# A change to a kernel

A Trainium2 kernel in raw Bass. Each change is traced through the code before it is run; then its result is given, and at the end why.

## The inputs

From the reference program:

~~~python
kernel_name = 'mk_xattn_ffn_d2_seqx_r4_72b4b3'
~~~

The reference program's inputs, by name, type and shape:

~~~text
x: float32 [8, 256, 256]
ctx_1024: float32 [8, 256, 256]
fside_Bx16xSxS2_0: float32 [8, 16, 256, 256]
mask_Bx1xSxS2_ik1: int32 [8, 1, 256, 256]
L0_xattn_W: float32 [256, 256]
L0_xattn_b: float32 [256]
L0_ffn_weight: float32 [256, 256]
L1_xattn_Wq: float32 [256, 256]
L1_xattn_Wk: float32 [256, 256]
L1_xattn_Wv: float32 [256, 256]
L1_xattn_Wo: float32 [256, 256]
L1_xattn_W1: float32 [1024, 256]
L1_xattn_b1: float32 [1024]
L1_xattn_W2: float32 [256, 1024]
L1_xattn_b2: float32 [256]
L1_xattn_g1: float32 [256]
L1_xattn_be1: float32 [256]
L1_xattn_g2: float32 [256]
L1_xattn_be2: float32 [256]
L1_ffn_Wr: float32 [256, 8]
L1_ffn_W1: float32 [8, 256, 1024]
L1_ffn_b1: float32 [8, 1024]
L1_ffn_W2: float32 [8, 1024, 256]
L1_ffn_b2: float32 [8, 256]
~~~

## The kernel

This version passes the check below. Parts that the changes do not touch are left out, as marked.

~~~python
from contextlib import ExitStack
import numpy as np
import concourse.bass as bass
from concourse import mybir
ALU = mybir.AluOpType
ACT = mybir.ActivationFunctionType
AX_X = mybir.AxisListType.X
F32 = mybir.dt.float32
F32R = mybir.dt.float32r
BF16 = mybir.dt.bfloat16
FP16 = mybir.dt.float16
I32 = mybir.dt.int32
U32 = mybir.dt.uint32
P = 128
NB, SEQ, D = 8, 256, 256
H, DK = 16, 16
QT = SEQ // P
DC = D // P
FF = 1024
FC = FF // P
NTILE = NB * QT
E = 8
CAP = max(4, -(-NB * SEQ * 2 // E))
ST = CAP // P
PAIRS = H // 2
# ... lines 26 to 33 left out
A, C = "A", "C"
# ... lines 35 to 37 left out
def seg_a(b):
    return Segment(A, b, 0 if isinstance(b, int) and b == 0 else b * 32 - 16)
def seg_c(b):
    return Segment(C, b, 240 if isinstance(b, int) and b == NB - 1 else b * 32 + 32)
def wait(eng, sem, value):
    if not (isinstance(value, int) and value <= 0):
        eng.wait_ge(sem, value)
def build(nc, a, out):
    with ExitStack() as ctx:
# ... lines 47 to 52 left out
        normed_dram = nc.dram_tensor("normed_dram", [NB * SEQ, D], F32).ap()
# ... lines 54 to 59 left out
        logits = sb("logits", [P, NTILE, E])
# ... lines 61 to 64 left out
        cols = sb("cols", [P, 2 * DC + FC])
# ... lines 66 to 81 left out
        b1e = sb("b1e", [P, E, FC])
# ... lines 83 to 85 left out
        bias_t = [lay(f"bias_t{i}", [P, H, SEQ]) for i in range(QT)]
        ctxT = {k: lay(f"ctxT_{k}", [P, DC, SEQ]) for k in (A, C)}
        v_raw = {k: lay(f"v_raw_{k}", [P, QT, D]) for k in (A, C)}
        v_rest = lay("v_rest", [P, QT, D])
        v_parts = {k: lay(f"v_parts_{k}", [P, QT, H, VW], BF16) for k in (A, C)}
        mask_int = lay("mask_int", [P, QT, SEQ], I32)
        mask_add = lay("mask_add", [P, QT, SEQ])
        part_h, part_l = lay("part_h", [P, DC, SEQ], F32R), lay("part_l", [P, DC, SEQ], F32R)
        q_stack, k_stack = {}, {}
        q_stack[A], k_stack[A] = (lay(f"{n}_stack_A", [P, DC, 4, SEQ], F32R) for n in "qk")
        neg = lay("neg", [P, 4, 2, SEQ])
        probs = lay("probs", [P, 2, 2, SEQ])
# ... lines 98 to 103 left out
        nrmT = lay("nrmT", [P, DC, SEQ])
        attnT = nrmT
        nrmT_c = lay("nrmT_c", [P, DC, SEQ])
# ... lines 107 to 110 left out
        hidT = lay("hidT", [P, FC, SEQ])
        q_rnd = lay("q_rnd", [P, QT, D])
        q_int = lay("q_int", [P, QT, D], BF16)
        q_intT = lay("q_intT", [P, DC, SEQ], BF16)
# ... lines 115 to 123 left out
        w_2 = lay("w_2", [P, FC, D])
# ... lines 125 to 135 left out
        q_stack[C], k_stack[C] = (lay(f"{n}_stack_C", [P, DC, 4, SEQ], F32R) for n in "qk")
# ... lines 137 to 166 left out
        hid_h, hid_l = sb("hid_h", [P, FC, CAP], F32R), sb("hid_l", [P, FC, CAP], F32R)
        w1e = sb("w1e", [P, DC, FF])
        w1_h, w1_l = sb("w1_h", [P, DC, FF], F32R), sb("w1_l", [P, DC, FF], F32R)
        w2e = sb("w2e", [P, FC, D])
        w2_h, w2_l = sb("w2_h", [P, FC, D], F32R), sb("w2_l", [P, FC, D], F32R)
# ... lines 172 to 177 left out
        ps_m = [psum(f"ps_m{i}") for i in range(2)]
# ... lines 179 to 186 left out
        pv_done = sem("pv_done")
# ... lines 188 to 197 left out
        sems = {n: sem(n) for n in (
# ... lines 199 to 203 left out
            "k_out", "v_out", "v_copied", "vc_step", "vc_ready",
            "xc_T", "xc_T_copied", "q_out", "xq_kept",
            "oc_T", "oc_T_copied", "wo_out", "y_ready", "yb_ready",
            "z_T", "z_T_copied", "f1_out", "gelu_done", "f2_out", "yf_ready",
            "aff_step", "x3_ready", "xr_T", "xr_T_copied", "logit_out", "logit_ready",
# ... lines 209 to 215 left out
        S = sems
# ... lines 217 to 221 left out
        def pe_transposes(bank, src, idn, last_sem):
            for c in range(DC):
                for t in range(QT):
                    ins = nc.tensor.matmul(bank[:, (c * QT + t) * P:(c * QT + t + 1) * P],
# ... lines 226 to 228 left out
        def pe_token_major(bank, actT, weight, last_sem):
            for t in range(QT):
                for c in range(DC):
                    ins = nc.tensor.matmul(bank[:, t * D:(t + 1) * D], actT[:, c, t * P:(t + 1) * P],
                                           weight[:, c, :], start=(c == 0), stop=(c == DC - 1))
            ins.then_inc(last_sem, 1)
        def pe_feature_major(bank, actT, weight, last_sem):
            for o in range(DC):
                for c in range(DC):
                    ins = nc.tensor.matmul(bank[:, o * SEQ:(o + 1) * SEQ], weight[:, c, o * P:(o + 1) * P],
                                           actT[:, c, :], start=(c == 0), stop=(c == DC - 1))
            ins.then_inc(last_sem, 1)
        def stack_number(kind, b):
            if kind == A:
                return b * 2 if isinstance(b, int) and b < 2 else b * 4 - 2
            return 30 if isinstance(b, int) and b == NB - 1 else b * 4 + 4
        def wait_stacked(eng, n, steps):
            wait(eng, S["stack_out_ac"], n * 2 + (steps + 1) // 2)
            wait(eng, S["stack_out_ve"], n * 2 + steps // 2)
        def pe_stack(pe, n, j, which, bank):
            if j == 0:
                wait(pe, S["part_l"], n + 1)
            r = slice(2 * DK * j, 2 * DK * (j + 1))
            first = 0 if which == "q" else 2
            for c in range(DC):
                for i, part in enumerate((part_h, part_l)):
                    ins = nc.tensor.matmul(bank[:, c * SEQ:(c + 1) * SEQ], select[r, first + i, :], part[r, c, :],
                                           start=(i == 0), stop=(i == 1))
            ins.then_inc(S["stack_fill"], 1)
        def unit_heads(u):
            quad, par = divmod(u % PAIRS, 2)
            return [4 * quad + par, 4 * quad + 2 + par]
        def pe_scores(pe, seg, u):
            g = seg.base + u
            qt = u // PAIRS
            if u == 0:
                wait_stacked(pe, stack_number(seg.kind, seg.b) + 1, 4)
            wait(pe, neg_ready, g - 1)
            for i, h in enumerate(unit_heads(u)):
                c, j = divmod(h // 2, 4)
                r = slice(4 * DK * (h % 2), 4 * DK * (h % 2 + 1))
                ins = nc.tensor.matmul(ps_s[u % 2][:, i * SEQ:(i + 1) * SEQ],
                                       q_stack[seg.kind][r, c, j, qt * P:(qt + 1) * P],
                                       k_stack[seg.kind][r, c, j, :], start=True, stop=True)
# ... lines 273 to 283 left out
        def pe_values(pe, seg, u):
            g = seg.base + u
            half = u % PAIRS // 4
            wait(pe, hi_ready, g + 1)
            wait(pe, lo_ready, g + 1)
            if u == 0:
                wait(pe, S["va_ready"] if seg.kind == A else S["vc_ready"], seg.b + 1)
            if u % 4 == 0:
                wait(pe, o_copied, half_base(seg) + u // 4 - 1)
            for i, h in enumerate(unit_heads(u)):
                col = h % 8 * VW
                n = 0
                for kb in range(QT):
                    for part in (p_hi, p_lo):
                        ins = nc.tensor.matmul(ps_o[half][:, col:col + VW],
# ... lines 299 to 302 left out
            ins.then_inc(pv_done, 1)
        def pe_side1(pe, s, b, prepare, finish):
            f = b - 1
            if prepare:
                nk, nq = stack_number(C, b), stack_number(C, b) + 1
                if s == 0:
                    wait(pe, ld["ctxT_C"], b * 16 + 16)
# ... lines 310 to 341 stand in the diff
                    wait(pe, S["oc_T_copied"], f + 1)
                    pe_token_major(ps_m[0], attnT, w_o, S["wo_out"])
# ... lines 344 to 387 stand in the diff
                            ins = nc.tensor.matmul(ps_m[1][:, t * E:(t + 1) * E], nrmT_c[:, c, t * P:(t + 1) * P],
                                                   w_r[:, c, :], start=(c == 0), stop=(c == DC - 1))
                    ins.then_inc(S["logit_out"], 1)
            if rest:
                if s == 4:
                    if isinstance(b, int) and b < 0:
# ... lines 394 to 396 left out
                    wait(pe, S["v_copied"], b + 1)
# ... lines 398 to 412 left out
                            ins = nc.tensor.matmul(ps_m0_bf16(c * QT + t), q_int[:, t, c * P:(c + 1) * P],
                                                   ident_b[:, :], start=True, stop=True, is_transpose=True)
                    ins.then_inc(S["q_int_T"], 1)
                if s == 12:
                    wait(pe, S["q_int_T_copied"], r + 1)
                    pe_token_major(ps_m[0], q_intT, w_b_ternT, S["tern_out"])
# ... lines 419 to 425 stand in the diff
                    pe_stack(pe, nk, 0, "k", ps_m[1])
                if s in (4, 5, 6):
                    wait_stacked(pe, nk, s - 3)
                    pe_stack(pe, nk, s - 3, "k", ps_m[1])
                if s == 7:
# ... lines 431 to 441 stand in the diff
            wait_apart(ve, *([ready] if ready else []))
            for t in range(QT):
                ins = nc.vector.bn_stats(st6[k][:, t, :], src(t))
            ins.then_inc(ln_bn[k], 1)
            wait_apart(ve, (ln_bn[k], b + 1))
            for t in range(QT):
                ins = nc.vector.bn_aggr(mv[k][:, t, :], st6[k][:, t, :])
            ins.then_inc(ln_stats[k], 1)
        nrm_used = {"A": S["qa_T"], "B": S["hb_T"], "C": S["xc_T"], "F": S["z_T"], "G": S["x3_ready"],
# ... lines 451 to 460 left out
        def xpair(b):
            return x_all[:, bass.ds(2 * b, 2), :]
        def ve_neg_scores(ve, seg, u):
            g = seg.base + u
            qt = u // PAIRS
            ready = []
            if u == 0 and seg.kind == A:
                ready = [(S["mask_ready"], seg.b + 1)]
            if u % PAIRS == 0 and seg.kind == C:
                ready = [(ld[f"bias{qt}"], seg.b * 16 + 16)]
            wait_apart(ve, (scores_ready, g + 1), (exp_ready, g - 3), *ready)
            for i, h in enumerate(unit_heads(u)):
                add = mask_add[:, qt, :] if seg.kind == A else bias_t[qt][:, h, :]
                ins = nc.vector.tensor_tensor_reduce(neg[:, u % 4, i, :], ps_s[u % 2][:, i * SEQ:(i + 1) * SEQ], add,
                                                     -1.0, 3.0e38, ALU.add, ALU.min, neg_max[:, u % 4, i:i + 1])
            ins.then_inc(neg_ready, 1)
        def ve_low_part(ve, seg, u):
            g = seg.base + u
            wait(ve, hi_ready, g + 1)
            wait(ve, pv_done, g - 3)
# ... lines 481 to 487 left out
        def ve_stack_copy(ve, n, j, stack, bank):
            wait(ve, S["stack_fill"], n * 4 + j + 1)
            nc.vector.tensor_copy(stack[:, :, j, :], bank[:, :].rearrange("p (c q) -> p c q", c=DC)
                                  ).then_inc(S["stack_out_ve"], 1)
        def ve_side1(ve, s, b, prepare, finish):
            f = b - 1
            if prepare:
# ... lines 495 to 506 stand in the diff
                    wait(ve, S["xq_kept"], b)
                    ve_ln_apply(ve, "C", b, xtile(b))
            if finish:
                if s == 4:
                    wait(ve, S["wo_out"], f + 1)
                    wait(ve, S["xq_kept"], f + 1)
                    wait(ve, S["yb_ready"], f)
                    nc.vector.tensor_tensor(y_attn[:, :, :], ps_m[0][:, :].rearrange("p (t d) -> p t d", t=QT),
                                            xq_res[:, :, :], ALU.add).then_inc(S["y_ready"], 1)
# ... lines 516 to 541 stand in the diff
                    wait(ve, S["x_biased"], r + 1)
                    nc.vector.tensor_tensor(xpair(r), ps_m[0][:, :].rearrange("p (t d) -> p t d", t=QT),
                                            xpair(r), ALU.add).then_inc(S["x1_ready"], 1)
                    ve_ln_stats(ve, "B", r, xtile(r), (S["x1_ready"], r + 1))
                if s == 6:
                    ve_ln_apply(ve, "B", r, xtile(r))
                if s == 9:
# ... lines 549 to 573 left out
                    for t in range(QT):
                        ins = nc.vector.scalar_tensor_tensor(y_quant[:, t, :], ps_m[0][:, t * D:(t + 1) * D],
                                                             q_scale[:, t:t + 1], w_b_row[:, :], ALU.mult, ALU.mult)
                    ins.then_inc(S["yq_ready"], 1)
            if prepare:
                nk, nq = stack_number(A, p), stack_number(A, p) + 1
                if s in (4, 6):
# ... lines 581 to 592 stand in the diff
            nc.vector.reciprocal(o_inv[:, i, :, :], o_raw[:, i, :, 3 * DK:VW]).then_inc(o_inv_ready, 1)
        def ac_exp(ac, seg, u):
            g = seg.base + u
            wait(ac, neg_ready, g + 1)
            wait(ac, pt_ready, g - 1)
            for i in range(2):
                ins = nc.scalar.activation(probs[:, u % 2, i, :], neg[:, u % 4, i, :], ACT.Exp,
                                           bias=neg_max[:, u % 4, i:i + 1], scale=-1.0)
            ins.then_inc(exp_ready, 1)
        def ac_high_part(ac, seg, u):
            g = seg.base + u
            wait(ac, pt_ready, g + 1)
            wait(ac, pv_done, g - 3)
# ... lines 606 to 610 left out
        def ac_stack_copy(ac, n, j, stack, bank):
            wait(ac, S["stack_fill"], n * 4 + j + 1)
            nc.scalar.copy(stack[:, :, j, :], bank[:, :].rearrange("p (c q) -> p c q", c=DC)
                           ).then_inc(S["stack_out_ac"], 1)
        def ac_side1(ac, s, b, prepare, finish):
            f = b - 1
            if prepare:
                nk, nq = stack_number(C, b), stack_number(C, b) + 1
# ... lines 619 to 637 stand in the diff
                    nc.scalar.copy(attnT[:, :, :].rearrange("p c q -> p (c q)"), ps_m[0][:, :]).then_inc(S["oc_T_copied"], 1)
                if s == 6:
                    wait(ac, S["z_T"], f + 1)
                    for c in range(DC):
# ... lines 642 to 657 stand in the diff
                if s == 4:
                    wait(ac, S["oa_T"], r + 1)
                    nc.scalar.copy(attnT[:, :, :].rearrange("p c q -> p (c q)"), ps_m[0][:, :]).then_inc(S["oa_T_copied"], 1)
                if s == 7:
                    wait(ac, S["hb_T"], r + 1)
                    nc.scalar.copy(nrmT[:, :, :].rearrange("p c q -> p (c q)"), ps_m[0][:, :]).then_inc(S["hb_T_copied"], 1)
                if s == 11:
                    wait(ac, S["q_int_T"], r + 1)
                    nc.scalar.copy(q_intT[:, :, :].rearrange("p c q -> p (c q)"), ps_m[0][:, 0:256].bitcast(BF16)
                                   ).then_inc(S["q_int_T_copied"], 1)
            if prepare:
                nk, nq = stack_number(A, p), stack_number(A, p) + 1
                if s == 2:
                    wait(ac, ld["ctxT_A"], p * 16 + 16)
                    ac_part_high(ac, nk, ctxT[A][:, :, :].rearrange("p c q -> p (c q)"), 1.0)
                if s in (3, 5):
                    ac_stack_copy(ac, nk, s - 3, k_stack[A], ps_m[1])
# ... lines 675 to 682 stand in the diff
            nc.scalar.copy(o_raw[:, i, :, :].rearrange("p h v -> p (h v)"), ps_o[i][:, 0:8 * VW]).then_inc(o_copied, 1)
        def po_rstd(po, k, b):
            wait_apart(po, (ln_stats[k], b + 1))
            nc.gpsimd.tensor_scalar(var_eps[k][:, :], mv[k][:, :, 1], EPS, None, ALU.add).then_inc(ln_eps[k], 1)
            wait(po, ln_eps[k], b + 1)
            nc.gpsimd.tensor_tensor(rstd[k][:, :], var_eps[k][:, :], half_neg[:, :], ALU.pow).then_inc(ln_rstd[k], 1)
        def po_split_values(po, k, b, ready, step_sem, ready_sem):
            raw = v_raw[k][:, :, :].rearrange("p t (h d) -> p t h d", h=H)
            rest = v_rest[:, :, :].rearrange("p t (h d) -> p t h d", h=H)
            part = [v_parts[k][:, :, :, n * DK:(n + 1) * DK] for n in range(3)]
            wait_apart(po, *ready)
            for t in range(QT):
                ins = nc.gpsimd.tensor_copy(part[0][:, t], raw[:, t])
            ins.then_inc(step_sem, 1)
            wait(po, step_sem, 4 * b + 1)
            for t in range(QT):
                ins = nc.gpsimd.tensor_tensor(rest[:, t], raw[:, t], part[0][:, t], ALU.subtract)
            ins.then_inc(step_sem, 1)
            wait_apart(po, (step_sem, 4 * b + 2))
            for t in range(QT):
                ins = nc.gpsimd.tensor_copy(part[1][:, t], rest[:, t])
            ins.then_inc(step_sem, 1)
            wait(po, step_sem, 4 * b + 3)
            for t in range(QT):
                ins = nc.gpsimd.tensor_tensor(raw[:, t], rest[:, t], part[1][:, t], ALU.subtract)
            ins.then_inc(step_sem, 1)
            wait_apart(po, (step_sem, 4 * b + 4))
            for t in range(QT):
                ins = nc.gpsimd.tensor_copy(part[2][:, t], raw[:, t])
            ins.then_inc(ready_sem, 1)
        def po_side1(po, s, b, prepare, finish):
            f = b - 1
# ... lines 715 to 736 stand in the diff
                    wait(po, S["aff_step"], 2 * f + 1)
                    nc.gpsimd.tensor_tensor(nrm["G"][:, :, :], nrm["G"][:, :, :], rows[:, 3:4, :].to_broadcast([P, QT, D]),
# ... lines 739 to 748 stand in the diff
                if s == 13:
                    wait(po, S["yq_ready"], r + 1)
                    nc.gpsimd.tensor_tensor(xpair(r), xpair(r), y_quant[:, :, :], ALU.add).then_inc(S["x2_ready"], 1)
            if prepare:
                if s == 2:
# ... lines 754 to 768 stand in the diff
        def po_o_normalise(po, half, kind, b, j):
            qt, i = divmod(j, 2)
            wait(po, o_copied, half + 1)
            nc.gpsimd.tensor_tensor(o_sum[:, i, :, :], o_raw[:, i, :, 0:DK], o_raw[:, i, :, DK:2 * DK],
                                    ALU.add).then_inc(o_add1, 1)
            wait(po, o_add1, half + 1)
            nc.gpsimd.tensor_tensor(o_sum[:, i, :, :], o_sum[:, i, :, :], o_raw[:, i, :, 2 * DK:3 * DK],
                                    ALU.add).then_inc(o_add2, 1)
            wait(po, o_add2, half + 1)
            wait(po, o_inv_ready, half + 1)
            if j == 0 and kind == A:
                wait(po, S["oc_T"], b - 1)
            if j == 0 and kind == C:
# ... lines 782 to 784 left out
            dst = attn[:, qt, i * P:(i + 1) * P].rearrange("p (h d) -> p h d", h=8)
# ... lines 786 to 795 left out
        def seg_c_units(b):
            if isinstance(b, int):
                return 0 if b < 0 else seg_c(b).base + UNITS
            return b * 32 + 48
        def half_base(seg):
            return S_half_a(seg.b) if seg.kind == A else S_half_c(seg.b)
# ... lines 802 to 839 left out
        def ve_seg(ve, main, prev, ahead, nxt, side):
# ... lines 841 to 848 left out
            walk(main, prev, ahead, nxt, first, slot, lambda pv: None,
                 lambda half, seg, j, units: ve_o_inverse(ve, half, j % 2), side)
        def ac_seg(ac, main, prev, ahead, nxt, side):
# ... lines 852 to 856 left out
            walk(main, prev, ahead, nxt, lambda m: ac_exp(ac, m, 0), slot, lambda pv: None,
                 lambda half, seg, j, units: ac_o_copy(ac, half, j % 2, units), side)
        def po_seg(po, main, prev, ahead, nxt, side):
            walk(main, prev, ahead, nxt, lambda m: None, lambda *x: None, lambda pv: None,
                 lambda half, seg, j, units: po_o_normalise(po, half, seg.kind, seg.b, j), side)
        def layers(eng, engine_seg, side1, side2):
            def iteration(b, finish=True, last_a=False):
                nxt_a = None if last_a else seg_a(b + 2)
                engine_seg(eng, seg_a(b + 1), seg_c(b - 1) if finish else None, finish, seg_c(b),
                           lambda s: side1(eng, s, b, True, finish))
                engine_seg(eng, seg_c(b), seg_a(b + 1), True, nxt_a,
                           lambda s: side2(eng, s, b, True, not last_a, finish))
# ... lines 869 to 872 left out
            iteration(0, finish=False)
            with eng.Fori(1, NB - 2) as b:
                iteration(b)
            iteration(NB - 2, last_a=True)
# ... lines 877 to 912 left out
        def po_start(po):
            nc.gpsimd.memset(half_neg[:, :], -0.5).then_inc(S["const_done"], 1)
            for k in (A, C):
# ... lines 916 to 928 left out
        def ve_route(ve):
# ... lines 930 to 935 left out
            ve.wait_ge(S["logit_ready"], NB)
            step(nc.vector.tensor_reduce(rt_max[:, :, :], logits[:, :, :], AX_X, ALU.max))
            step(nc.vector.tensor_tensor(rt_shift[:, :, :], logits[:, :, :], every_expert(rt_max), ALU.subtract))
# ... lines 939 to 958 left out
        def ve_threshold(ve):
            nc.vector.memset(counts[:, 0, :], float(CAP)).then_inc(S["rank_step"], 1)
            ve.wait_ge(S["rank_step"], 1)
            with ve.Fori(0, ROUNDS) as n:
                nc.vector.tensor_tensor(cand[:, :, :, :].rearrange("p k o e -> p k (o e)").bitcast(I32),
                                        cur[:, :, :].bitcast(I32).to_broadcast([P, 4, E]),
                                        bits[:, bass.ds(n, 1), :].rearrange("p o (k e) -> p (o k) e", k=4),
# ... lines 966 to 988 left out
        def pe_ranks(flags, last_sem):
            nc.tensor.matmul(ps_m[1][:, 0:P], upper_b[:, :], tok(flags), start=True, stop=False)
            for t in range(NTILE - 1):
                rest = NTILE - 1 - t
                ins = nc.tensor.matmul(ps_m[1][:, (t + 1) * E:P].rearrange("p (t e) -> p t e", e=E), ones_b[:, :],
                                       flags[:, t:t + 1, :].to_broadcast([P, rest, E]),
                                       start=False, stop=(rest == 1))
# ... lines 996 to 1025 left out
        def ve_onehot(ve, e):
            wait(ve, S["comp_out"], e)
            for t in range(NTILE):
                ins = nc.vector.tensor_scalar(onehot[:, t, :], iota[:, :], slot[:, t, bass.ds(e, 1)], None, ALU.is_equal)
# ... lines 1030 to 1051 left out
        def ve_expert(ve, e, par, more, more_onehot):
            for hc in range(FC):
                wait(ve, S["act_done"], e * FC + hc + 1)
                if hc == 0:
                    wait(ve, S["w2_out"], 2 * e)
                nc.vector.tensor_copy(hid_h[:, hc, :], hid_e[:, hc % 4, :]).then_inc(S["hid_step"], 1)
                wait(ve, S["hid_step"], e * FC + hc + 1)
                nc.vector.tensor_tensor(hid_l[:, hc, :], hid_e[:, hc % 4, :], hid_h[:, hc, :].bitcast(F32),
                                        ALU.subtract).then_inc(S["hid_ready"], 1)
                if more and hc == 4:
# ... lines 1062 to 1064 left out
            for i in range(2):
                wait(ve, S["w2_out"], 2 * e + i + 1)
                wait(ve, S["y_gated"], 2 * e)
                nc.vector.tensor_tensor(y_e[:, 2 * i:2 * i + 2, :], ps_o[i][:, :].rearrange("p (s d) -> p s d", s=2),
                                        b2e[:, bass.ds(e, 1), :].to_broadcast([P, 2, D]), ALU.add
# ... lines 1070 to 1072 left out
        def pe_compact(pe, e):
            wait(pe, S["onehot_ready"], e + 1)
            wait(pe, S["comp_copied"], e)
            for st in range(ST):
                for t in range(NTILE):
                    ins = nc.tensor.matmul(ps_c[:, st * 8:st * 8 + 5], onehot[:, t, st * P:(st + 1) * P],
                                           info[:, t, bass.ds(e, 1), :].rearrange("p o c -> p (o c)"),
# ... lines 1080 to 1089 left out
        def pe_expert(pe, e, more):
            wait(pe, S["xT_ready"], e + 1)
            wait(pe, S["w1_lo"], e + 1)
            for hc in range(FC):
                wait(pe, S["act_done"], e * FC + max(hc - 2, 0))
                cols_h = slice(hc * P, (hc + 1) * P)
                n = 0
                for c in range(DC):
                    for w, xT in ((w1_h, xT_h), (w1_h, xT_l), (w1_l, xT_h)):
                        ins = nc.tensor.matmul(ps_h[hc % 3][:, :], w[:, c, cols_h], xT[:, c, :],
# ... lines 1100 to 1102 left out
                if hc == 1 and more:
                    pe_compact(pe, e + 1)
            wait(pe, S["w2_lo"], e + 1)
            for i in range(2):
# ... lines 1107 to 1109 left out
                for st in (2 * i, 2 * i + 1):
                    n = 0
                    for hc in range(FC):
                        if st == 0:
                            wait(pe, S["hid_ready"], e * FC + hc + 1)
                        for hid, w in ((hid_h, w2_h), (hid_h, w2_l), (hid_l, w2_h)):
                            ins = nc.tensor.matmul(ps_o[i][:, (st % 2) * D:(st % 2 + 1) * D],
                                                   hid[:, hc, st * P:(st + 1) * P], w[:, hc, :],
                                                   start=(n == 0), stop=(n == 3 * FC - 1))
# ... lines 1119 to 1125 left out
        def ac_high_w1(ac, e, parts):
            for n in parts:
                half = slice((n % 2) * 512, (n % 2 + 1) * 512)
                nc.scalar.copy(w1_h[:, n // 2, half], w1e[:, n // 2, half]).then_inc(S["w1_hi"], 1)
# ... lines 1130 to 1135 left out
        def ac_expert(ac, e, par, more):
            for hc in range(FC):
                wait(ac, S["w1_out"], e * FC + hc + 1)
                wait(ac, S["hid_ready"], e * FC + max(hc - 3, 0))
                nc.scalar.activation(hid_e[:, hc % 4, :], ps_h[hc % 3][:, :], ACT.Gelu,
                                     bias=b1e[:, bass.ds(e, 1), hc:hc + 1].rearrange("p o c -> p (o c)")
                                     ).then_inc(S["act_done"], 1)
                if hc < 4:
                    if hc == 0:
                        wait(ac, ld["w2e"], 16 * e + 16)
                        wait(ac, S["w2_out"], 2 * e)
                    ac_high_w2(ac, e, hc)
# ... lines 1148 to 1159 left out
        def po_gather(po, e, par):
            wait_apart(po, (S["idx_ready"], e + 1), (S["xg_T"], e))
            for st in range(ST):
                nc.gpsimd.indirect_dma_start(xg[:, st, :], None, normed_dram,
                                             bass.IndirectOffsetOnAxis(ap=idx[par][:, st:st + 1], axis=0)
                                             ).then_inc(S["gathered"], 16)
        def po_low_w1(po, e):
            for n in range(4):
                half = slice((n % 2) * 512, (n % 2 + 1) * 512)
                wait(po, S["w1_hi"], 4 * e + n + 1)
                ins = nc.gpsimd.tensor_tensor(w1_l[:, n // 2, half], w1e[:, n // 2, half],
                                              w1_h[:, n // 2, half].bitcast(F32), ALU.subtract)
# ... lines 1172 to 1178 left out
        def po_scatter(po, e, par):
            for st in range(ST):
                wait_apart(po, (S["y_gated"], 2 * e + st // 2 + 1), (S["scattered"], e * ST * 16))
                nc.gpsimd.indirect_dma_start(out, bass.IndirectOffsetOnAxis(ap=idx[par][:, st:st + 1], axis=0),
# ... lines 1183 to 1203 left out
        def _(sp):
            def load_a(b):
                if not (isinstance(b, int) and b == 0):
                    wait(sp, S["part_l"], stack_number(A, b - 1) + 1)
                sp.dma_start(ctxT[A][:, :, :], a["ctxT"][b]).then_inc(ld["ctxT_A"], 16)
            def load_va_mask(b):
# ... lines 1210 to 1212 left out
                sp.dma_start(v_raw[A][:, :, :], a["ctx"][b]).then_inc(ld["v_A"], 16)
            def load_c(b):
                wait(sp, S["v_out"], b)
                sp.dma_start(ctxT[C][:, :, :], a["ctxT"][b]).then_inc(ld["ctxT_C"], 16)
            def load_bias(b, qt):
                if not (isinstance(b, int) and b == 0):
                    wait(sp, neg_ready, seg_c(b - 1).base + PAIRS * (qt + 1))
                sp.dma_start(bias_t[qt][:, :, :], a["bias"][b][:, qt]).then_inc(ld[f"bias{qt}"], 16)
# ... lines 1221 to 1226 left out
            load_a(0)
# ... lines 1228 to 1234 left out
            for dst, src in ((w_a, "w_a"), (had, "had"), (w_k, "w_k"), (w_v, "w_v"), (w_q, "w_q"),
                             (w_o, "w_o"), (w_1, "w_1"), (w_2, "w_2"), (w_r, "w_r")):
# ... lines 1237 to 1239 left out
            load_va_mask(1)
            load_c(0)
            for qt in range(QT):
                load_bias(0, qt)
            load_a(1)
            for dst, src, n in ((moe_f32, "moe_f32", 2), (bits, "bits", 3), (b1e, "b1e", 3)):
                sp.dma_start(dst[:, :] if n == 2 else dst[:, :, :], a[src]).then_inc(ld["moe_const"], 16)
            def iteration(b, finish=True, last_a=False):
                if not last_a:
                    load_va_mask(b + 2)
                load_c(b + 1)
                if finish:
                    store(b - 1)
                if not last_a:
                    load_a(b + 2)
                for qt in range(QT):
                    load_bias(b + 1, qt)
            iteration(0, finish=False)
            with sp.Fori(1, NB - 2) as b:
                iteration(b)
            iteration(NB - 2, last_a=True)
            store(NB - 2)
            store(NB - 1)
            sp.wait_ge(S["logit_ready"], NB)
            sp.dma_start(w1e[:, :, :], a["w1e"][0]).then_inc(ld["w1e"], 16)
            sp.dma_start(w2e[:, :, :], a["w2e"][0]).then_inc(ld["w2e"], 16)
# ... lines 1266 to 1278 left out
        def _(pe):
            pe.wait_ge(ld["const"], 16 * N_CONST)
            pe_start(pe)
            layers(pe, pe_seg, pe_side1, pe_side2)
# ... lines 1283 to 1289 left out
        def _(ve):
            ve.wait_ge(ld["const"], 16 * N_CONST)
            ve_start(ve)
            layers(ve, ve_seg, ve_side1, ve_side2)
# ... lines 1294 to 1299 left out
        def _(ac):
            ac.wait_ge(ld["const"], 16 * N_CONST)
            ac_start(ac)
            layers(ac, ac_seg, ac_side1, ac_side2)
# ... lines 1304 to 1306 left out
        def _(po):
            po.wait_ge(ld["const"], 16 * N_CONST)
            po_start(po)
            layers(po, po_seg, po_side1, po_side2)
# ... lines 1311 to 1315 left out
def kernel(**inputs):
# ... lines 1317 to 1324 left out
    arrays = {
# ... lines 1326 to 1334 left out
        "w_1": i["L1_xattn_W1"].T, "w_2": i["L1_xattn_W2"].T, "w_r": i["L1_ffn_Wr"],
        "w1e": i["L1_ffn_W1"], "w2e": i["L1_ffn_W2"],
        "b1e": i["L1_ffn_b1"].reshape(E, FC, P).transpose(2, 0, 1),
        "b2e": i["L1_ffn_b2"],
        "rows": np.stack([i["L0_xattn_b"], i["L1_xattn_b2"], i["L1_xattn_g2"], i["L1_xattn_be2"]]),
        "cols": np.concatenate([i["L1_xattn_g1"].reshape(DC, P).T,
                                i["L1_xattn_be1"].reshape(DC, P).T, i["L1_xattn_b1"].reshape(FC, P).T], 1),
# ... lines 1342 to 1352 left out
    out = nc.dram_tensor("out", [NB * SEQ, D], F32, kind="ExternalOutput").ap()
# ... lines 1354 to 1359 left out
    for k in ("w_a", "had", "w_b", "w_q", "w_k", "w_v", "w_o", "w_1", "w_2", "w_r"):
# ... lines 1361 to 1365 left out
    return r.results[0]["out"].reshape(NB, SEQ, D)
# ... lines 1367 to 1371 left out
~~~

## The check

Each version is built for the chip and then run in the instruction-level simulator with its race detector on. The run must end, and the outputs must be finite and agree with the reference within bounds. A version can fail by a data race, a semaphore race, a deadlock, NaN or inf, wrong values, a read of memory that it has not written, or a refusal by the build. The simulator fills memory that was never written with NaN and refuses most reads of bytes that still belong to an earlier tile.

## Change 1, to the kernel above

~~~diff
--- before.py
+++ after.py
@@ -310,32 +310,33 @@
                     wait(pe, S["logit_ready"], b - 1)
                     wait_stacked(pe, nk - 1, 4)
                     pe_feature_major(ps_m[1], ctxT[C], w_k, S["k_out"])
+                if s in (1, 2, 3, 4):
+                    wait_stacked(pe, nk, s - 1)
+                    pe_stack(pe, nk, s - 1, "k", ps_m[1])
+                if s == 1:
                     wait(pe, S["yq_ready"], b + 1)
                     pe_token_major(ps_m[0], ctxT[C], w_v, S["v_out"])
-                if s == 1:
-                    pe_stack(pe, nk, 0, "k", ps_m[1])
-                    wait(pe, S["v_copied"], b + 1)
-                    pe_stack(pe, nk, 1, "k", ps_m[0])
-                if s == 2:
-                    wait_stacked(pe, nk, 2)
-                    pe_stack(pe, nk, 2, "k", ps_m[1])
-                    pe_stack(pe, nk, 3, "k", ps_m[0])
-                if s == 3:
+                if s == 5:
                     wait(pe, ln_done["C"], b + 1)
                     wait_stacked(pe, nk, 4)
                     pe_transposes(ps_m[1], nrm["C"], ident, S["xc_T"])
-                if s == 4:
+                if s == 6:
                     wait(pe, S["xc_T_copied"], b + 1)
                     pe_feature_major(ps_m[1], nrmT_c, w_q, S["q_out"])
-                if s == 5:
+                if s == 7:
                     pe_stack(pe, nq, 0, "q", ps_m[1])
-                if s == 6:
-                    wait_stacked(pe, nq, 1)
-                    pe_stack(pe, nq, 1, "q", ps_m[1])
+                    wait(pe, S["v_copied"], b + 1)
+                    if finish:
+                        wait(pe, S["z_T_copied"], f + 1)
+                    pe_stack(pe, nq, 1, "q", ps_m[0])
+                if s == 8:
+                    wait_stacked(pe, nq, 2)
+                    pe_stack(pe, nq, 2, "q", ps_m[1])
+                    pe_stack(pe, nq, 3, "q", ps_m[0])
             if finish:
                 if s == 3:
                     wait(pe, o_ready, S_half_c(f) + 4)
-                    wait(pe, S["v_copied"], b)
+                    wait(pe, S["v_copied"], b + 1 if prepare else b)
                     wait(pe, S["yf_ready"], f)
                     pe_transposes(ps_m[0], attn, ident, S["oc_T"])
                 if s == 4:
@@ -344,44 +345,43 @@
                 if s == 6:
                     wait(pe, ln_done["F"], f + 1)
                     pe_transposes(ps_m[0], nrm["F"], ident, S["z_T"])
-                if s in (7, 9):
-                    hc0 = 0 if s == 7 else FC // 2
-                    if s == 7:
+                if s in (9, 10, 12, 13):
+                    n = (9, 10, 12, 13).index(s)
+                    if n == 0:
                         wait(pe, S["z_T_copied"], f + 1)
+                        wait(pe, S["logit_ready"], f)
                         if prepare:
-                            wait_stacked(pe, nq, 2)
-                        wait(pe, S["logit_ready"], f)
-                    else:
+                            wait_stacked(pe, nq, 4)
+                    if n == 2:
                         wait(pe, S["gelu_done"], f * 2 + 1)
-                    for hc in range(hc0, hc0 + FC // 2):
-                        bank = ps_m[(hc // 2) % 2]
+                    for hc in (2 * n, 2 * n + 1):
                         for c in range(DC):
-                            ins = nc.tensor.matmul(bank[:, (hc % 2) * SEQ:(hc % 2 + 1) * SEQ],
+                            ins = nc.tensor.matmul(ps_m[n % 2][:, (hc % 2) * SEQ:(hc % 2 + 1) * SEQ],
                                                    w_1[:, c, hc * P:(hc + 1) * P], nrmT[:, c, :],
                                                    start=(c == 0), stop=(c == DC - 1))
-                    ins.then_inc(S["f1_out"], 1)
-                if s == 11:
+                    if n % 2 == 1:
+                        ins.then_inc(S["f1_out"], 1)
+                if s == 15:
                     wait(pe, S["gelu_done"], f * 2 + 2)
-                    for t in range(QT):
-                        for hc in range(FC):
-                            ins = nc.tensor.matmul(ps_m[0][:, t * D:(t + 1) * D], hidT[:, hc, t * P:(t + 1) * P],
-                                                   w_2[:, hc, :], start=(hc == 0), stop=(hc == FC - 1))
-                    ins.then_inc(S["f2_out"], 1)
-            if prepare:
-                if s == 11:
-                    wait_stacked(pe, nq, 2)
-                    pe_stack(pe, nq, 2, "q", ps_m[1])
+                    pe_f2(0)
+        def pe_f2(quarter):
+            t, half = divmod(quarter, 2)
+            for hc in range(half * FC // 2, (half + 1) * FC // 2):
+                ins = nc.tensor.matmul(ps_m[0][:, t * D:(t + 1) * D], hidT[:, hc, t * P:(t + 1) * P],
+                                       w_2[:, hc, :], start=(hc == 0), stop=(hc == FC - 1))
+            if quarter == 3:
+                ins.then_inc(S["f2_out"], 1)
+        def pe_side2(pe, s, b, rest, prepare, finish):
+            r, p, f = b + 1, b + 2, b - 1
+            if finish:
+                if s in (0, 1, 2):
+                    pe_f2(s + 1)
                 if s == 12:
-                    wait_stacked(pe, nq, 3)
-                    pe_stack(pe, nq, 3, "q", ps_m[1])
-        def pe_side2(pe, s, b, rest, prepare, router):
-            r, p, f = b + 1, b + 2, b - 1
-            if router:
-                if s == 0:
                     wait(pe, ln_done["R"], f + 1)
-                    wait(pe, S["gelu_done"], f * 2 + 2)
+                    if prepare:
+                        wait_stacked(pe, stack_number(A, p) + 1, 4)
                     pe_transposes(ps_m[1], nrm["R"], ident, S["xr_T"])
-                if s == 1:
+                if s == 13:
                     wait(pe, S["xr_T_copied"], f + 1)
                     for t in range(QT):
                         for c in range(DC):
@@ -419,7 +419,6 @@
             if prepare:
                 nk, nq = stack_number(A, p), stack_number(A, p) + 1
                 if s == 3:
-                    wait(pe, S["logit_ready"], f + 1)
                     wait(pe, S["wb_copied"], 2)
                     if not (isinstance(p, int) and p == 0):
                         wait_stacked(pe, nk - 1, 4)
@@ -431,11 +430,9 @@
                     wait(pe, ln_done["A"], p + 1)
                     wait_stacked(pe, nk, 4)
                     pe_transposes(ps_m[1], nrm["A"], ident, S["qa_T"])
-                if s == 9:
-                    pe_stack(pe, nq, 0, "q", ps_m[1])
-                if s in (10, 11, 12):
-                    wait_stacked(pe, nq, s - 9)
-                    pe_stack(pe, nq, s - 9, "q", ps_m[1])
+                if s in (8, 9, 10, 11):
+                    wait_stacked(pe, nq, s - 8)
+                    pe_stack(pe, nq, s - 8, "q", ps_m[1])
         def ps_m0_bf16(i):
             return ps_m[0][:, 0:256].bitcast(BF16)[:, i * P:(i + 1) * P]
         def ve_ln_stats(ve, k, b, src, ready=None):
@@ -495,12 +492,12 @@
                 nk, nq = stack_number(C, b), stack_number(C, b) + 1
                 if s == 0:
                     ve_part_low(ve, nk, ps_m[1][:, :], 1.0)
-                if s in (1, 2):
-                    ve_stack_copy(ve, nk, 2 * s - 1, k_stack[C], ps_m[0])
-                if s == 4:
+                if s in (2, 4):
+                    ve_stack_copy(ve, nk, s - 1, k_stack[C], ps_m[1])
+                if s == 6:
                     ve_part_low(ve, nq, ps_m[1][:, :], DK ** -0.5)
-                if s in (6, 12):
-                    ve_stack_copy(ve, nq, 1 if s == 6 else 3, q_stack[C], ps_m[1])
+                if s in (7, 8):
+                    ve_stack_copy(ve, nq, 2 * s - 13, q_stack[C], ps_m[0])
                 if s == 0:
                     ve_ln_stats(ve, "C", b, xtile(b), (S["x2_ready"], b + 1))
                 if s == 1:
@@ -516,26 +513,27 @@
                     ve_ln_stats(ve, "F", f, lambda t: y_attn[:, t, :], (S["y_ready"], f + 1))
                 if s == 5:
                     ve_ln_apply(ve, "F", f, lambda t: y_attn[:, t, :])
-                if s == 12:
+        def ve_side2(ve, s, b, rest, prepare, finish):
+            r, p, f = b + 1, b + 2, b - 1
+            if finish:
+                if s == 3:
                     wait(ve, S["f2_out"], f + 1)
                     wait(ve, S["yb_ready"], f + 1)
                     nc.vector.tensor_tensor(y_ffn[:, :, :], ps_m[0][:, :].rearrange("p (t d) -> p t d", t=QT),
                                             y_bias[:, :, :], ALU.add).then_inc(S["yf_ready"], 1)
                     ve_ln_stats(ve, "G", f, lambda t: y_ffn[:, t, :], (S["yf_ready"], f + 1))
-                if s == 13:
+                if s == 4:
                     ve_ln_apply(ve, "G", f, lambda t: y_ffn[:, t, :])
-                if s == 14:
+                if s == 7:
                     ve_ln_stats(ve, "R", f, xtile(f), (S["x3_ready"], f + 1))
-                if s == 15:
+                if s == 8:
                     wait(ve, S["stored_n"], f * 16)
                     ve_ln_apply(ve, "R", f, xtile(f))
-        def ve_side2(ve, s, b, rest, prepare, router):
-            r, p, f = b + 1, b + 2, b - 1
-            if router and s == 2:
-                wait(ve, S["logit_out"], f + 1)
-                nc.vector.tensor_copy(logits[:, bass.ds(2 * f, 2), :],
-                                      ps_m[1][:, 0:QT * E].rearrange("p (t e) -> p t e", t=QT)
-                                      ).then_inc(S["logit_ready"], 1)
+                if s == 14:
+                    wait(ve, S["logit_out"], f + 1)
+                    nc.vector.tensor_copy(logits[:, bass.ds(2 * f, 2), :],
+                                          ps_m[1][:, 0:QT * E].rearrange("p (t e) -> p t e", t=QT)
+                                          ).then_inc(S["logit_ready"], 1)
             if rest:
                 if s == 5:
                     wait(ve, S["wa_out"], r + 1)
@@ -581,12 +579,12 @@
                     ve_stack_copy(ve, nk, s - 3, k_stack[A], ps_m[1])
                 if s == 7:
                     ve_part_low(ve, nq, ps_m[1][:, :], DK ** -0.5)
-                if s in (10, 12):
-                    ve_stack_copy(ve, nq, s - 9, q_stack[A], ps_m[1])
-                if s == 5:
+                if s in (9, 11):
+                    ve_stack_copy(ve, nq, s - 8, q_stack[A], ps_m[1])
+                if s == 1:
                     first = isinstance(p, int) and p == 0
                     ve_ln_stats(ve, "A", p, xtile(p), (ld["x0"], 16) if first else (ld["x"], 16))
-                if s == 6:
+                if s == 2:
                     ve_ln_apply(ve, "A", p, xtile(p))
         def ve_o_inverse(ve, half, i):
             wait(ve, o_copied, half + 1)
@@ -619,19 +617,20 @@
                 if s == 0:
                     wait(ac, S["k_out"], b + 1)
                     ac_part_high(ac, nk, ps_m[1][:, :], 1.0)
+                if s in (1, 3):
+                    ac_stack_copy(ac, nk, s - 1, k_stack[C], ps_m[1])
+                if s == 2:
                     wait(ac, S["v_out"], b + 1)
                     wait(ac, S["vc_ready"], b)
                     nc.scalar.copy(v_raw[C][:, :, :].rearrange("p c q -> p (c q)"), ps_m[0][:, :]).then_inc(S["v_copied"], 1)
-                if s in (1, 2):
-                    ac_stack_copy(ac, nk, 2 * s - 2, k_stack[C], ps_m[1])
-                if s == 3:
+                if s == 5:
                     wait(ac, S["xc_T"], b + 1)
                     nc.scalar.copy(nrmT_c[:, :, :].rearrange("p c q -> p (c q)"), ps_m[1][:, :]).then_inc(S["xc_T_copied"], 1)
-                if s == 4:
+                if s == 6:
                     wait(ac, S["q_out"], b + 1)
                     ac_part_high(ac, nq, ps_m[1][:, :], DK ** -0.5)
-                if s in (5, 11):
-                    ac_stack_copy(ac, nq, 0 if s == 5 else 2, q_stack[C], ps_m[1])
+                if s in (7, 8):
+                    ac_stack_copy(ac, nq, 2 * s - 14, q_stack[C], ps_m[1])
             if finish:
                 if s == 3:
                     wait(ac, S["oc_T"], f + 1)
@@ -642,16 +641,16 @@
                         ins = nc.scalar.activation(nrmT[:, c, :], ps_m[0][:, c * SEQ:(c + 1) * SEQ], ACT.Identity,
                                                    bias=cols[:, DC + c:DC + c + 1], scale=cols[:, c:c + 1])
                     ins.then_inc(S["z_T_copied"], 1)
-                if s in (8, 10):
-                    hc0 = 0 if s == 8 else FC // 2
-                    wait(ac, S["f1_out"], f * 2 + (1 if s == 8 else 2))
+                if s in (11, 14):
+                    hc0 = 0 if s == 11 else FC // 2
+                    wait(ac, S["f1_out"], f * 2 + (1 if s == 11 else 2))
                     for hc in range(hc0, hc0 + FC // 2):
                         ins = nc.scalar.activation(hidT[:, hc, :], ps_m[(hc // 2) % 2][:, (hc % 2) * SEQ:(hc % 2 + 1) * SEQ],
                                                    ACT.Gelu, bias=cols[:, 2 * DC + hc:2 * DC + hc + 1])
                     ins.then_inc(S["gelu_done"], 1)
-        def ac_side2(ac, s, b, rest, prepare, router):
+        def ac_side2(ac, s, b, rest, prepare, finish):
             r, p, f = b + 1, b + 2, b - 1
-            if router and s == 0:
+            if finish and s == 12:
                 wait(ac, S["xr_T"], f + 1)
                 nc.scalar.copy(nrmT_c[:, :, :].rearrange("p c q -> p (c q)"), ps_m[1][:, :]).then_inc(S["xr_T_copied"], 1)
             if rest:
@@ -675,8 +674,8 @@
                 if s == 7:
                     wait(ac, S["qa_T"], p + 1)
                     ac_part_high(ac, nq, ps_m[1][:, :], DK ** -0.5)
-                if s in (9, 11):
-                    ac_stack_copy(ac, nq, s - 9, q_stack[A], ps_m[1])
+                if s in (8, 10):
+                    ac_stack_copy(ac, nq, s - 8, q_stack[A], ps_m[1])
         def ac_o_copy(ac, half, i, units):
             wait(ac, pv_done, units)
             wait(ac, o_ready, half - 1)
@@ -715,22 +714,25 @@
             if prepare:
                 if s == 0:
                     po_rstd(po, "C", b)
-                if s == 1:
-                    ready = ((S["v_copied"], b + 1), (pv_done, seg_c_units(b - 1)))
-                    po_split_values(po, C, b, ready, S["vc_step"], S["vc_ready"])
-                if s == 6:
+                if s == 5:
                     wait_apart(po, (ln_done["C"], b + 1), (S["y_ready"], b))
                     nc.gpsimd.tensor_copy(xq_res[:, :, :], nrm["C"][:, :, :]).then_inc(S["xq_kept"], 1)
             if finish:
                 if s == 4:
                     po_rstd(po, "F", f)
-                if s == 5:
+                if s == 6:
                     wait(po, ln_done["F"], f + 1)
                     nc.gpsimd.tensor_tensor(y_bias[:, :, :], y_attn[:, :, :], rows[:, 1:2, :].to_broadcast([P, QT, D]),
                                             ALU.add).then_inc(S["yb_ready"], 1)
-                if s == 12:
+            if prepare and s == 6:
+                ready = ((S["v_copied"], b + 1), (pv_done, seg_c_units(b - 1)))
+                po_split_values(po, C, b, ready, S["vc_step"], S["vc_ready"])
+        def po_side2(po, s, b, rest, prepare, finish):
+            r, p, f = b + 1, b + 2, b - 1
+            if finish:
+                if s == 3:
                     po_rstd(po, "G", f)
-                if s == 13:
+                if s == 4:
                     wait(po, ln_done["G"], f + 1)
                     nc.gpsimd.tensor_tensor(nrm["G"][:, :, :], nrm["G"][:, :, :], rows[:, 2:3, :].to_broadcast([P, QT, D]),
                                             ALU.mult).then_inc(S["aff_step"], 1)
@@ -739,10 +741,8 @@
                                             ALU.add).then_inc(S["aff_step"], 1)
                     wait(po, S["aff_step"], 2 * f + 2)
                     nc.gpsimd.tensor_tensor(xpair(f), xpair(f), nrm["G"][:, :, :], ALU.add).then_inc(S["x3_ready"], 1)
-                if s == 14:
+                if s == 7:
                     po_rstd(po, "R", f)
-        def po_side2(po, s, b, rest, prepare, router):
-            r, p = b + 1, b + 2
             if rest:
                 if s == 5:
                     po_rstd(po, "B", r)
@@ -754,15 +754,15 @@
                     wait(po, S["part_h"], stack_number(A, p) + 1)
                     nc.gpsimd.tensor_tensor(part_l[:, :, :], ctxT[A][:, :, :], part_h[:, :, :].bitcast(F32),
                                             ALU.subtract).then_inc(S["part_l"], 1)
-                if s == 3:
+                if s == 8:
                     wait_apart(po, (ld["mask"], p * 16 + 16), (neg_ready, seg_a_units(p - 1)))
                     nc.gpsimd.tensor_scalar(mask_add[:, :, :], mask_int[:, :, :], 0, MASKED,
                                             ALU.is_equal, ALU.mult).then_inc(S["mask_ready"], 1)
                     ready = ((ld["v_A"], p * 16 + 16), (pv_done, seg_a_units(p - 1)))
                     po_split_values(po, A, p, ready, S["va_step"], S["va_ready"])
-                if s == 5:
+                if s == 1:
                     po_rstd(po, "A", p)
-                if s == 6:
+                if s == 2:
                     wait(po, ln_done["A"], p + 1)
                     nc.gpsimd.tensor_tensor(xpair(p), xpair(p), rows[:, 0:1, :].to_broadcast([P, QT, D]),
                                             ALU.add).then_inc(S["x_biased"], 1)
~~~

### Trace

1. Hunks in diff order.
 - PE side1 prepare: k stacks at s=1..4, all in `ps_m[1]`; v projection to s=1; xc_T to s=5; q_out to s=6; q stacks at s=7,8 over `ps_m[1]` and `ps_m[0]`.
 - PE side1 finish: `v_copied` count for oc_T; f1 in four parts at s=9,10,12,13; f2 split into `pe_f2` quarters (s=15, then side2 s=0,1,2).
 - PE side2: xr_T to s=12, logits to s=13; the `logit_ready` wait at s=3 goes; A's q stacks at s=8..11.
 - VE: stack copies follow; G and R layer norms go from side1 s=12..15 to side2 s=3,4,7,8; logits copy to s=14; A's norm to s=1,2.
 - AC: copies follow; v copy at s=2; Gelu at s=11,14; xr_T copy at s=12.
 - PO: `xq_kept` s=5, C value split s=6; G and R work to side2 s=3,4,7; mask and A value split s=8; A's norm s=1,2.
 - No SP hunk.

2. k stacks of C. PE waits `wait_stacked(pe, nk, s - 1)`, for 0, 1, 2, 3 steps at s=1..4. AC copies j=0,2 at s=1,3; VE copies j=1,3 at s=2,4. With b=1, nk=8: the s=4 fill asks `stack_out_ac` for 18 and `stack_out_ve` for 17, given by AC's s=3 and VE's s=2 copies. `ps_m[1]` is never refilled before its copy. xc_T at s=5 asks for all four. Closed.

3. v in `ps_m[0]`. v is written at s=1, copied by AC at s=2, and oc_T at s=3 waits `b + 1 if prepare else b`. AC's `vc_ready` b comes from the previous iteration's split. The split moved to s=6 keeps both its waits. Closed.

4. q stacks of C. Fill 0 waits `part_l` nq+1, after both reads of q_out. Fill 1 in `ps_m[0]` waits `v_copied` b+1 and `z_T_copied` f+1, which frees z_T. Fills 2 and 3 wait two steps, one per copier. VE's `2 * s - 13` gives 1 and 3; AC's `2 * s - 14` gives 0 and 2. f1's first part waits all four. In iteration 0, without finish, side2 s=3 waits `nk - 1` = 5, which is C0's q stack. Closed.

5. f1 and f2. Parts n=0..3 use banks 0,1,0,1; n=2 waits `gelu_done` 2f+1, and f2 waits 2f+2. Does the split break f2's sum? Quarter 0 takes t=0, hc 0..3 with start at hc=0; quarter 1 takes hc 4..7; quarters 2 and 3 do the same for t=1. The Trainium skill's PSUM page says a first matmul clears the written bits of the whole bank in its quadrants, but t=0's sum is complete before t=1's start. `f2_out` rises once, at quarter 3. Closed.

6. `ps_m[0]` after f2. VE reads it at side2 s=3 and raises `yf_ready`. Does the transpose for seg A at PE side2 s=4 await this? Formerly the `ln_done["R"]` wait at s=0 implied it; now it sits at s=12. The lines after `if s == 4:` are partly left out, so whether `yf_ready` is waited there stays open.

7. `ps_m[1]` at side2. After `gelu_done` 2f+2 the bank is free for A's k_out at s=3, so dropping `logit_ready` f+1 is harmless there. xr_T at s=12 waits A's q stack; logits at s=13 are copied at s=14; the next side1 s=0 waits `logit_ready` b-1, which covers f. Closed.

8. SP has a program order of its own. Its iteration reads `load_va_mask(b + 2)`, `load_c(b + 1)`, `store(b - 1)`, `load_a(b + 2)`, then the bias loads. What must `store(f)` await? Its body is left out, but VE waits `wait(ve, S["stored_n"], f * 16)` just before `ve_ln_apply(ve, "R", f, xtile(f))`: `stored_n` counts the stores of the R-normalised rows, and `normed_dram` is what `po_gather` reads later. A correct store(f) therefore cannot issue before the R norm of f exists. Formerly that norm finished in side1 s=15, before any side2 slot needed `load_a(b + 2)`. Now it finishes in side2 s=8.

9. Who needs `load_a(b + 2)`? AC side2 s=2: `wait(ac, ld["ctxT_A"], p * 16 + 16)` with p=b+2. Counts: `load_a(0)` and `load_a(1)` precede the loop, giving 32; iteration 0 has no store and issues `load_a(2)`, giving 48, which serves p=2. Iteration 1: store(0), then `load_a(3)`; AC at side2 s=2 wants 3*16+16 = 64.

10. Iteration 1 on the other queues, f=0.
 - AC stops at side2 s=2 with `ctxT_A` at 48, so `ac_part_high` never raises `part_h` for nk = stack_number(A, 3) = 10.
 - PO side2 s=2 does `wait(po, S["part_h"], stack_number(A, p) + 1)`, for 11, and stops. Its `po_rstd(po, "G", f)` sits at s=3, behind that.
 - VE's G at side2 s=4 needs PO's rstd, so VE cannot get past it.
 - `x3_ready` (PO s=4), R statistics (VE s=7) and `ln_done["R"]` (VE s=8) never come.
 - SP stays in store(0) and never reaches `load_a(3)`.

 The cycle is store(0) → R norm of 0 → PO s=3 → PO s=2 → AC s=2 → `load_a(3)` → store(0).

11. Can anything break it? An SP wait blocks what follows on SP, and `load_a` is the only printed source for `ctxT_A`. PO's finish block at s=3 follows its prepare block at s=2 in program order. The old code had G and R entirely in side1, ahead of PO's s=2. The sole escape would be a store that does not await the R norm, and it would store the wrong rows of `nrm["R"]`.

12. Does step 6's race come first? In iteration 1 PE at side2 s=3 takes A's k for p=3; its first stack fill needs `part_l` 11, which PO's stopped s=2 would write. Whether PE gets as far as the s=4 transpose turns on unprinted lines. The race is only possible, while the stop holds on every schedule.

13. Forecast: the bank and stack handoffs count out correctly. SP's unchanged order places a store that needs side2 s=8 ahead of a load that side2 s=2 needs. The run should stop in iteration 1 with AC, PO, VE and SP in one cycle; the open `yf_ready` question ranks second.

Verdict before the run: it deadlocks (chance of passing: 4 in 100).

### Result

The version deadlocked.

~~~text
DeadlockException: Deadlock detected!
simulate(): machine quiescent with 14 timeline(s) still parked — deadlock:
  Core 0: PL waits for ACT, ACT waits for SP, SP waits for PL.
  The program has branches, so an instruction said to be still to come may never run.
  Core 0: PL is stuck at I-9609 (TensorTensor, kernel.py:755): part_h (Sem156) is 10 and must be >= 11. ACT I-8026 (Activation, kernel.py:607) adds 1 on each pass of its loop, and ACT is stuck in that loop at I-10392; 7 more instructions would add to it.
  Core 0: ACT is stuck at I-10392 (FusedRegOps, just before kernel.py:607): ld_ctxT_A (Sem104) is 48 and must be >= 64. SP I-144 (DMACopy, kernel.py:1208) would add 16, but comes 5 instructions after I-10260, where SP is stuck.
  Core 0: SP is stuck at I-10260 (FusedRegOps, just before kernel.py:1223): x3_ready (Sem201) is 0 and must be >= 1. PL I-9636 (TensorTensor, kernel.py:743) would add 1, but comes 11 instructions after I-9609, where PL is stuck;
~~~

## Trying a fix

Steps 8 to 10 of the trace found this fault. The message matches: PL needs `part_h` 11 and has 10, ACT needs `ld_ctxT_A` 64 and has 48, and SP waits for `x3_ready` 1 inside `store(0)`. A repair must issue `load_a(b + 2)` before `store(b - 1)`.

~~~diff
--- before.py
+++ after.py
@@ -1249,8 +1249,8 @@
                     load_va_mask(b + 2)
                 load_c(b + 1)
+                if not last_a:
+                    load_a(b + 2)
                 if finish:
                     store(b - 1)
-                if not last_a:
-                    load_a(b + 2)
                 for qt in range(QT):
                     load_bias(b + 1, qt)
~~~

In iteration 1 `load_a(3)` waits only for `part_l` 7, already given in iteration 0, so `ctxT_A` reaches 64 without the R norm. The bias loads stay behind the store, but they serve `seg_c(b + 1)`, whose first unit comes after side2 s=8. No wait or count changes. The main risk is step 6: a missing `yf_ready` wait in the left-out lines would now show as a race on `ps_m[0]`. Chance of passing: 85 in 100.

The patched version passed the check.

The run confirms that `load_a(b + 2)` ahead of the store ends the cycle, a cure with no wait loosened. It shows no race on `ps_m[0]`; it was not run on a chip. Only the SP order that the change had left alone is given up. "A repair must issue" is too strong: A's part split on AC and PO, its stack fills on PE and their copies on AC and VE could instead move together behind the G and R work, which is untested.

## Why change 1 failed

SP takes its waits and DMA issues in program order, so a load printed behind a blocked store cannot start. Before the change, PO did the G work in `po_side1`, ahead of A's split in `po_side2`, and that protected the same SP lines. A chip would hang too (not run): the Trainium skill's page on debugging hangs names unsatisfiable semaphore waits as a cause.

The trace in hindsight. The forecast of a deadlock was right, and steps 8 to 10 decided it. Step 10's "store(0) → R norm of 0 → PO s=3" is false as the chain: SP stands at `x3_ready`, which PO raises at side2 s=4, before the R norm. Step 11's "The sole escape would be a store that does not await the R norm" is false likewise: the wait on `x3_ready` alone closes the cycle. Both rested on the left-out body of `store`, inferred from `stored_n`. Step 8's "cannot issue before the R norm of f exists" is their source and is too wide: the wait that holds SP needs only PO's side2 s=4. Step 13's "AC, PO, VE and SP in one cycle" is false as well: the message gives PL, ACT and SP, and VE is only held up behind ACT. Step 7's "A's k_out at s=3" is false: `k_out` is raised by C's projection, and PE's side2 s=3 makes the first fill of A's k stack. Step 12's "turns on unprinted lines" is false too: that fill, `pe_stack(pe, nk, 0, "k", ps_m[1])`, waits for `part_l` 11, so in iteration 1 PE stops at s=3, before the s=4 transpose. Step 6's doubt about `yf_ready` also rests on left-out lines. The patched version keeps those PE lines and drew no race report, so the checker found none there.

To carry over. When work that feeds a DMA store moves later in a pipelined loop, replay the issuing queue's own program order, and check that no load behind the store is needed by an instruction ahead of the moved work.
